# Context input transposed on the host and loaded straight into a two-slot buffer for the K and V projections

A Trainium2 kernel in raw Bass, reviewed for correctness before it was run.

## The reference

~~~python
import numpy as np
import jax
import jax.numpy as jnp
def _softmax(x, axis=-1):
    return jax.nn.softmax(x, axis=axis)
def _gelu(x):
    return jax.nn.gelu(x, approximate=True)
def _silu(x):
    return jax.nn.silu(x)
def _sigmoid(x):
    return jax.nn.sigmoid(x)
def _layernorm(x, axis=-1, eps=1e-05):
    m = jnp.mean(x, axis=axis, keepdims=True)
    v = jnp.var(x, axis=axis, keepdims=True)
    return (x - m) / jnp.sqrt(v + eps)
def _scatter_add(tgt, idx, src, axis=0):
    return tgt.at[idx].add(src)
def _segment_sum(src, seg, n):
    return jax.ops.segment_sum(src, seg, n)
kernel_name = 'mk_xattn_ffn_d1_seqx_r4_355d5a'
def setup_inputs(seed: int=0):
    np.random.seed(seed)
    _w = jnp.asarray
    def _rec_inputs():
        import jax
        import jax.numpy as jnp
        _rk = jax.random.key(seed)
        x = -0.0002928 + 1 * jax.random.normal(jax.random.fold_in(_rk, 1), (32, 128, 256), jnp.float32)
        _lenS = 128 - jax.random.randint(jax.random.fold_in(_rk, 7), (32,), 0, max(1, 128 // 4) + 1, jnp.int32)
        _lenS2 = 128 - jax.random.randint(jax.random.fold_in(_rk, 8), (32,), 0, max(1, 128 // 4) + 1, jnp.int32)
        _ctx_1024P = jax.random.normal(jax.random.fold_in(_rk, 11), (32, 16, 256), jnp.float32)
        _ctx_1024c = jax.random.dirichlet(jax.random.fold_in(_rk, 511), 0.3 * jnp.ones((16,), jnp.float32), (32, 128))
        _ctx_1024t = jnp.einsum('bsk,bkd->bsd', _ctx_1024c, _ctx_1024P)
        _ctx_1024t = _ctx_1024t * jax.lax.rsqrt(jnp.mean(jnp.square(_ctx_1024t)) + 1e-12) * 0.953939
        ctx_1024 = -1.39393e-06 + 0.999914 * (_ctx_1024t + 0.3 * jax.random.normal(jax.random.fold_in(_rk, 611), (32, 128, 256), jnp.float32))
        return (x, ctx_1024)
    x, ctx_1024 = _rec_inputs()
    def _L0_xattn_setup():
        import jax, jax.numpy as jnp
        import numpy as np
        N_HEADS = 16
        D_MODEL = 256
        D_K = D_MODEL // N_HEADS
        B, T = (2, 512)
        key = jax.random.key(seed)
        ks = jax.random.split(key, 12)
        s = 1.0 / np.sqrt(D_MODEL)
        inp = {'q': jax.random.normal(ks[0], (B, T, D_MODEL), jnp.float32), 'k': jax.random.normal(ks[1], (B, T, D_MODEL), jnp.float32), 'v': jax.random.normal(ks[2], (B, T, D_MODEL), jnp.float32), 'Wq': jax.random.normal(ks[3], (D_MODEL, D_MODEL), jnp.float32) * s, 'bq': jax.random.normal(ks[4], (D_MODEL,), jnp.float32) * s, 'Wk': jax.random.normal(ks[5], (D_MODEL, D_MODEL), jnp.float32) * s, 'bk': jax.random.normal(ks[6], (D_MODEL,), jnp.float32) * s, 'Wv': jax.random.normal(ks[7], (D_MODEL, D_MODEL), jnp.float32) * s, 'bv': jax.random.normal(ks[8], (D_MODEL,), jnp.float32) * s, 'Wo': jax.random.normal(ks[9], (D_MODEL, D_MODEL), jnp.float32) * s, 'bo': jax.random.normal(ks[10], (D_MODEL,), jnp.float32) * s, 'alpha': jnp.ones((1, N_HEADS, 1, 1), jnp.float32) * 10.0}
        return inp
    _L0_xattn_all = _L0_xattn_setup()
    _L0_xattn_in = {k: v for k, v in _L0_xattn_all.items() if k in ('Wq', 'bq', 'Wk', 'bk', 'Wv', 'bv', 'Wo', 'bo', 'alpha')}
    del _L0_xattn_all
    def _L0_ffn_setup():
        import jax, jax.numpy as jnp
        import numpy as np
        B, T, D, H, E, K = (2, 1024, 256, 1024, 8, 2)
        key = jax.random.key(seed)
        ks = jax.random.split(key, 5)
        scale = 0.02
        x = jax.random.normal(ks[0], (B, T, D), dtype=jnp.float32)
        Wr = jax.random.normal(ks[1], (D, E), dtype=jnp.float32) * scale
        W1 = jax.random.normal(ks[2], (E, D, H), dtype=jnp.float32) * scale
        b1 = jnp.zeros((E, H), dtype=jnp.float32)
        W2 = jax.random.normal(ks[3], (E, H, D), dtype=jnp.float32) * scale
        b2 = jnp.zeros((E, D), dtype=jnp.float32)
        return {'x': x, 'Wr': Wr, 'W1': W1, 'b1': b1, 'W2': W2, 'b2': b2}
    _L0_ffn_all = _L0_ffn_setup()
    _L0_ffn_in = {k: v for k, v in _L0_ffn_all.items() if k in ('Wr', 'W1', 'b1', 'W2', 'b2')}
    del _L0_ffn_all
    return {'x': x, 'ctx_1024': ctx_1024, 'L0_xattn_Wq': _L0_xattn_in['Wq'], 'L0_xattn_bq': _L0_xattn_in['bq'], 'L0_xattn_Wk': _L0_xattn_in['Wk'], 'L0_xattn_bk': _L0_xattn_in['bk'], 'L0_xattn_Wv': _L0_xattn_in['Wv'], 'L0_xattn_bv': _L0_xattn_in['bv'], 'L0_xattn_Wo': _L0_xattn_in['Wo'], 'L0_xattn_bo': _L0_xattn_in['bo'], 'L0_xattn_alpha': _L0_xattn_in['alpha'], 'L0_ffn_Wr': _L0_ffn_in['Wr'], 'L0_ffn_W1': _L0_ffn_in['W1'], 'L0_ffn_b1': _L0_ffn_in['b1'], 'L0_ffn_W2': _L0_ffn_in['W2'], 'L0_ffn_b2': _L0_ffn_in['b2']}
def reference(x, ctx_1024, L0_xattn_Wq, L0_xattn_bq, L0_xattn_Wk, L0_xattn_bk, L0_xattn_Wv, L0_xattn_bv, L0_xattn_Wo, L0_xattn_bo, L0_xattn_alpha, L0_ffn_Wr, L0_ffn_W1, L0_ffn_b1, L0_ffn_W2, L0_ffn_b2):
    import jax
    import jax.numpy as jnp
    def _L0_xattn_ref(q, k, v, Wq, bq, Wk, bk, Wv, bv, Wo, bo, alpha):
        import jax, jax.numpy as jnp
        import numpy as np
        N_HEADS = 16
        D_MODEL = 256
        D_K = D_MODEL // N_HEADS
        B, T = (2, 512)
        Bsz, Tlen, _ = q.shape
        def proj(x, W, b):
            y = x @ W + b
            return y.reshape(Bsz, Tlen, N_HEADS, D_K).transpose(0, 2, 1, 3)
        qh = proj(q, Wq, bq)
        kh = proj(k, Wk, bk)
        vh = proj(v, Wv, bv)
        scores = jnp.einsum('bhqd,bhkd->bhqk', qh, kh)
        norm_q = jnp.linalg.norm(qh, axis=-1)
        norm_k = jnp.linalg.norm(kh, axis=-1)
        D_udps = (norm_q[..., :, None] + norm_k[..., None, :]) ** 2
        D_safe = jnp.where(D_udps == 0.0, jnp.inf, D_udps)
        scores = alpha * 4.0 * scores / D_safe
        attn = jax.nn.softmax(scores, axis=-1)
        out = jnp.einsum('bhqk,bhkd->bhqd', attn, vh)
        out = out.transpose(0, 2, 1, 3).reshape(Bsz, Tlen, D_MODEL)
        return out @ Wo + bo
    def _L0_ffn_ref(x, Wr, W1, b1, W2, b2):
        import jax, jax.numpy as jnp
        import numpy as np
        B, T, D, H, E, K = (2, 1024, 256, 1024, 8, 2)
        logits = jnp.einsum('btd,de->bte', x, Wr)
        probs = jax.nn.softmax(logits, axis=-1)
        w, idx = jax.lax.top_k(probs, K)
        w = w / jnp.sum(w, axis=-1, keepdims=True)
        dispatch = jnp.sum(jax.nn.one_hot(idx, E, dtype=x.dtype) * w[..., None], axis=-2)
        h = jax.nn.gelu(jnp.einsum('btd,edh->ebth', x, W1) + b1[:, None, None, :], approximate=False)
        y = jnp.einsum('ebth,ehd->ebtd', h, W2) + b2[:, None, None, :]
        out = jnp.einsum('ebtd,bte->btd', y, dispatch)
        return out
    x = x + _L0_xattn_ref(_layernorm(x, axis=-1), ctx_1024, ctx_1024, L0_xattn_Wq, L0_xattn_bq, L0_xattn_Wk, L0_xattn_bk, L0_xattn_Wv, L0_xattn_bv, L0_xattn_Wo, L0_xattn_bo, L0_xattn_alpha)
    x = x + _L0_ffn_ref(_layernorm(x, axis=-1), L0_ffn_Wr, L0_ffn_W1, L0_ffn_b1, L0_ffn_W2, L0_ffn_b2)
    return x
_drawn_inputs = setup_inputs
def setup_inputs(seed=0):
    import zlib
    import numpy as np
    out = dict(_drawn_inputs(seed))
    spreads = {'L0_xattn_alpha': (10.0, 0.2), 'L0_ffn_b1': (0.0, 0.362), 'L0_ffn_b2': (0.0, 0.1)}
    factors = {'L0_xattn_bk': 3.395}
    for name, (base, spread) in spreads.items():
        noise = np.random.default_rng([zlib.crc32(name.encode()), seed]).standard_normal(out[name].shape)
        drawn = base * np.exp(spread * noise) if base else spread * noise
        out[name] = jnp.asarray(drawn.astype(out[name].dtype))
    for name, factor in factors.items():
        out[name] = (out[name] * factor).astype(out[name].dtype)
    return out
~~~

## The kernel before

This version passed the check below.

Parts that the change does not touch are left out, as marked.

~~~python
from contextlib import ExitStack
import numpy as np
import concourse.bass as bass
from concourse import mybir
F32, BF16, F16, I32 = mybir.dt.float32, mybir.dt.bfloat16, mybir.dt.float16, mybir.dt.int32
ALU, ACT, AX = mybir.AluOpType, mybir.ActivationFunctionType, mybir.AxisListType
P = 128
NB, D, NH, DK = 32, 256, 16, 16
NP = NB // 2
T = NB * P
DC = D // P
NE, H = 8, 1024
HC = H // P
EPS = 1e-5
TWO = 2
SLOT = TWO * P
NSLOT = 2 * T // SLOT + NE - 1
REGION = T + SLOT
REC = D + NE + 1
NSPLIT = 3
STRIP = 32
RROWS = NSPLIT * STRIP
VC = 32
X_SCALE = 2.0 ** 11
QK_SCALE = 2.0 ** 12
ONE = 1 << 23
LN2 = float(np.log(2.0))
CHAINS = {
# ... lines 29 to 46 left out
PLACE = {event: (chain, i, len(events)) for chain, events in CHAINS.items() for i, event in enumerate(events)}
TURNS = [
# ... lines 49 to 57 left out
def build(nc, ctx, io):
    (x, c, wq, bq, wk, bk, wv, bv, wo, bo, alpha, wr, w1, b1, w2, b2, out) = io
    sems = {}
    def sig(event):
        name = PLACE[event][0] if event in PLACE else event
        if name not in sems:
            sems[name] = ctx.enter_context(nc.semaphore(name))
# ... lines 65 to 70 left out
    turns = [(what, it + d, freed, (it + d) // 2 + 1 if what == "rank" else it + d + 1 if b is None else 2 * (it + d) + b + 1)
             for it in range(-1, NP + 3) for what, d, freed, b in TURNS
             if 0 <= it + d < NP and (what != "rank" or (it + d) % 2)]
    turns.append(("cnt", 0, "cnt", 1))
    place = {(what, p): i for i, (what, p, _, _) in enumerate(turns)}
    xrec_d = nc.dram_tensor("xrec", [NE * REGION + SLOT, REC], I32).ap()
    w2s_d = nc.dram_tensor("w2s", [NE, P, 2 * HC * D], F16).ap()
    def alloc(stack, name, shape, dt):
        return stack.enter_context(nc.sbuf_tensor(name, shape, dt))
    def bank(name, shape, dt):
        return ctx.enter_context(nc.psum_tensor(name, shape, dt))
# ... lines 82 to 113 left out
    gen = [bank(f"gen{i}", [P, 512], F32) for i in range(3)]
    def turn(what, p):
        return gen[place[what, p] % 3]
    def turn_free(what, p):
        i = place[what, p] - 3
        return at(turns[i][2], turns[i][3])
    def pe_turn(pe, what, p):
        if place[what, p] >= 3:
            pe.wait_ge(*turn_free(what, p))
        return turn(what, p)
    with ExitStack() as a:
        wq_sb = alloc(a, "wq_sb", [P, DC, D], F32)
        wk_sb = alloc(a, "wk_sb", [P, DC, D], F32)
        wv_sb = alloc(a, "wv_sb", [P, DC, D], F32)
        wo_sb = alloc(a, "wo_sb", [P, DC, D], F32)
        wr_sb = alloc(a, "wr_sb", [P, DC, NE], F32)
# ... lines 130 to 132 left out
        bv_sb = alloc(a, "bv_sb", [P, D], F32)
        bv_wide = alloc(a, "bv_wide", [P, DC, P], F32)
        bo_sb = alloc(a, "bo_sb", [P, D], F32)
        al = alloc(a, "al", [P, NH], F32)
        amax = alloc(a, "amax", [P, 1], F32)
        abig = alloc(a, "abig", [P, 1], I32)
        arec = alloc(a, "arec", [P, 1], I32)
        escale = alloc(a, "escale", [P, 1], F32)
        colscale = alloc(a, "colscale", [P, 2 * NH], F32)
        signs = alloc(a, "signs", [P, 2 * NH], F32)
        idf = alloc(a, "idf", [P, P], F32)
        idb = alloc(a, "idb", [P, P], BF16)
        lstrict = alloc(a, "lstrict", [P, P], BF16)
        rank8 = alloc(a, "rank8", [P, 4, NE], F32)
        padrec = alloc(a, "padrec", [P, REC], I32)
        zrow = alloc(a, "zrow", [P, D], F32)
        mhalf = alloc(a, "mhalf", [P, 1], F32)
        io8 = alloc(a, "io8", [P, 4, NE], I32)
        tok = alloc(a, "tok", [P, 1], I32)
        wl = alloc(a, "wl", [P, 2048], F32)
        wst = alloc(a, "wst", [P, 2, 2048], F16)
        wss = alloc(a, "wss", [P, 1], F32)
        wdg = alloc(a, "wdg", [P, P], F32)
        wkk = alloc(a, "wkk", [P, 1], I32)
        wsc = alloc(a, "wsc", [P, 1], I32)
        wcl = alloc(a, "wcl", [P, 1], F32)
        pair = lambda name, shape, dt: [alloc(a, f"{name}{b}", shape, dt) for b in range(2)]
        xin, cin, xn = pair("xin", [P, D], F32), pair("cin", [P, D], F32), pair("xn", [P, D], F32)
        xct = pair("xct", [P, 2 * DC, P], F32)
        norm_bufs = {name: [[alloc(a, f"{name}{b}_{k}", [P, w], F32) for k, w in (("st6", 6), ("mv", 2), ("var", 1), ("rstd", 1))]
                            for b in range(2)] for name in ("ln", "lm")}
        qk = alloc(a, "qk", [P, 2, 2 * NH, DK], F32)
        qk2 = alloc(a, "qk2", [P, 2, 2 * NH, DK], F32)
        qu = pair("qu", [P, NH, DK], F32)
        ku = pair("ku", [P, 2, 2, 4, 2, DK], F32)
        n2 = alloc(a, "n2", [P, 2, 2 * NH], F32)
        na = {k: alloc(a, f"na_{k}", [P, 2, 2 * NH], I32 if k in ("mant", "ex") else F32)
              for k in ("mant", "ex", "exf", "ln", "ah", "y", "y2", "n2y2", "rn", "coef", "r1", "r2")}
        ar = alloc(a, "ar", [P, 2, 2, RROWS], BF16)
        qt, kt = pair("qt", [P, 2, P], F32), pair("kt", [P, 2, 2, P], F32)
        aq = pair("aq", [RROWS + NSPLIT, P], BF16)
        kbr = pair("kbr", [RROWS, P], BF16)
        uk = pair("uk", [RROWS + NSPLIT, NH * P], BF16)
        vz = pair("vz", [P, 2, NH, VC], F32)
        th, tw = pair("th", [P, 1024], F32), pair("tw", [P, 2, 4, P], F32)
        tm = pair("tm", [P, 8], F32)
        mhl = pair("mhl", [P, 2, 8], BF16)
        negb = alloc(a, "negb", [P, P], BF16)
        pt = pair("pt", [P, 2, 512], F32)
        osb = alloc(a, "osb", [P, 512], F32)
        rz = alloc(a, "rz", [P, 4, 4], F32)
        on = alloc(a, "on", [P, D], F32)
        ot = alloc(a, "ot", [P, DC, P], F32)
        xres, xb = pair("xres", [P, D], F32), pair("xb", [P, D], F32)
        x1 = pair("x1", [P, D], F32)
        xn2 = pair("xn2", [P, D], F32)
        xn2t = alloc(a, "xn2t", [P, DC, P], F32)
        rec = pair("rec", [P, 4, REC], I32)
        r = {k: alloc(a, f"r_{k}", [P, 4, NE], F32)
             for k in ("l", "q", "eq", "v", "oh1", "oh2", "w1", "w2", "pos", "m1", "m2")}
        rs = {k: alloc(a, f"rs_{k}", [P, 4], F32)
              for k in ("l1", "l2", "d", "e", "vm", "sm", "v1", "v2", "pos1", "pos2")}
        hot = alloc(a, "hot", [P, 4, NE], BF16)
        acc2 = alloc(a, "acc2", [P, 4, NE], BF16)
        idx = alloc(a, "idx", [P, 2, 4], I32)
        b1r = alloc(a, "b1r", [NE * HC, P], F32)
        b1q = alloc(a, "b1q", [P, NE, HC], F32)
        b1ss = alloc(a, "b1ss", [P, NE], F32)
        def weight_tile(which, ex, part):
            if which == 1:
                return w1s[:, ex:ex + 1, part, :, :].rearrange("p o k h -> p (o k h)")
            return wst[:, part, :]
        def slot_bcast(t):
            return t[0:1, :].unsqueeze(1).to_broadcast([1, NSLOT, NE])
        def sync_program(sp):
            for dst, src in ((wq_sb, wq), (wk_sb, wk), (wv_sb, wv), (wo_sb, wo), (wr_sb, wr)):
                sp.dma_start(dst[:, :, :], src.rearrange("(k q) n -> q k n", q=P)).then_inc(sig("set_w"), 16)
            sp.dma_start(b1r[:, :], b1.rearrange("e (m q) -> (e m) q", q=P)).then_inc(sig("set_w"), 16)
            def load(b, p):
                row = (2 * p + b) * P
                if p:
                    sp.wait_ge(*at(f"xn{b}", p))
                sp.dma_start(xin[b][:, :], x[row:row + P, :]).then_inc(sig(f"ldx{b}"), 16)
                if p:
                    sp.wait_ge(*at(f"xct{b}", p))
                sp.dma_start(cin[b][:, :], c[row:row + P, :]).then_inc(sig(f"ldc{b}"), 16)
            def residual(b, p):
                if p:
                    sp.wait_ge(*at(f"xb{b}", p))
                row = (2 * p + b) * P
                sp.dma_start(xres[b][:, :], x[row:row + P, :]).then_inc(sig(f"ldr{b}"), 16)
            def load_weights(p):
                if p:
                    sp.wait_ge(*at("wlo", p))
                if p < NE:
                    src = w1[p:p + 1, :, :].rearrange("o (k q) h -> q (o k) h", q=P)
                else:
                    src = w2[p - NE:p - NE + 1, :, :].rearrange("o (k q) h -> q (o k) h", q=P)
                sp.dma_start(wl[:, :].rearrange("q (k h) -> q k h", k=DC if p < NE else HC), src).then_inc(sig("ldw"), 16)
            def store_x1(b, p):
                sp.wait_ge(*at(f"x1{b}", p + 1))
                row = (2 * p + b) * P
                sp.dma_start(out[row:row + P, :], x1[b][:, :]).then_inc(sig(f"stx{b}"), 16)
            def flat_rows(p):
                for b in range(2):
                    sp.wait_ge(*at(f"rowk{b}", p + 1))
                    if p:
                        sp.wait_ge(*at(f"su{2 * b + 1}", p))
                    for s in range(NSPLIT):
                        dst = uk[b][RROWS + s:RROWS + s + 1, :].rearrange("o (j k) -> o j k", k=P)
                        sp.dma_start(dst, kbr[b][s * STRIP:s * STRIP + NH, :]).then_inc(sig(f"flat{b}"), 16)
            def store_w2(p):
                sp.wait_ge(*at("wlo", p + 1))
                sp.dma_start(w2s_d[p - NE:p - NE + 1, :, :].rearrange("o q h -> q (o h)"),
                             wst[:, :, :].rearrange("q s h -> q (s h)")).then_inc(sig("stw"), 16)
            for it in range(-2, NP + 2):
# ... lines 249 to 265 left out
                if it == -2:
                    sp.wait_ge(*at("set_pool", 4))
                    for i in range(TWO):
                        row = NE * REGION + i * P
                        sp.dma_start(xrec_d[row:row + P, :], padrec[:, :]).then_inc(sig("set_pad"), 16)
                    sp.wait_ge(*at("set_dve", 1))
                    sp.dma_start(out[T:T + P, :], zrow[:, :]).then_inc(sig("set_pad"), 16)
            sp.wait_ge(*at("cnt_i", 1))
            for e in range(0, NE, 2):
                row = sp.value_load(cnt_i[0:1, e:e + 1], min_val=0, max_val=T)
                sp.dma_start(xrec_d[bass.ds(row + e * REGION, SLOT), :].rearrange("(i q) w -> q i w", q=P),
                             padrec[:, :].unsqueeze(1).to_broadcast([P, TWO, REC])).then_inc(sig("pad_sp"), 16)
            sp.wait_ge(*dma("pad_sp", NE // 2))
            for b in range(2):
                sp.wait_ge(*dma(f"stx{b}", NP))
            sp.wait_ge(*dma("stw", NE))
            sp.wait_ge(*dma("set_pad", TWO + 1))
        def tensor_program(pe):
            pe.wait_ge(*at("set_pool", 2))
            pe.wait_ge(*dma("set_w", 6))
            pe.transpose(gen[0][:, 0:NE * HC], b1r[:, :], idf[0:NE * HC, 0:NE * HC]).then_inc(sig("set_bt"), 1)
            pe.wait_ge(*dma("set_v", 5))
            for k in range(DC):
                ins = pe.transpose(gen[2][:, k * P:(k + 1) * P], bv_sb[:, k * P:(k + 1) * P], idf[:, :])
            ins.then_inc(sig("set_bvt"), 1)
            pe.wait_ge(*at("set_dve", 2))
            pe.wait_ge(*at("set_b", 2))
            pe.matmul(pv_ps[:, 0:NE], ones_f[:, :], b1ss[:, :], start=True, stop=True).then_inc(sig("set_bs"), 1)
            pe.wait_ge(*at("set_bv", 1))
            for k in range(DC):
                ins = pe.matmul(gen[1][:, 0:D], bv_wide[:, k, :], wo_sb[:, k, :], start=(k == 0), stop=(k == DC - 1))
            ins.then_inc(sig("set_bvo"), 1)
            pe.wait_ge(*dma("set_uk", 2 * NSPLIT - 1))
            pe.wait_ge(*at("set_b", 3))
            pe.wait_ge(*at("set_bo", 1))
            def norm(b, p):
                g = pe_turn(pe, f"xct{b}", p)
                pe.wait_ge(*at(f"xn{b}", p + 1))
                pe.wait_ge(*dma(f"ldc{b}", p + 1))
                for i, src in enumerate((xn[b], cin[b])):
                    for k in range(DC):
                        o = (DC * i + k) * P
                        ins = pe.transpose(g[:, o:o + P], src[:, k * P:(k + 1) * P], idf[:, :])
                ins.then_inc(sig(f"xct{b}"), 1)
            def project(b, p):
                pe.wait_ge(*at(f"xce{b}", p + 1))
                g = pe_turn(pe, f"qk{b}", p)
                pe.matmul(g[:, :], ones_b[0:RROWS, :], bqp[:, :], start=True, stop=False)
                for i, w in ((0, wq_sb), (1, wk_sb)):
                    for k in range(DC):
                        ins = pe.matmul(g[:, i * D:(i + 1) * D], xct[b][:, DC * i + k, :], w[:, k, :],
                                        start=False, stop=(i == 1 and k == DC - 1))
                ins.then_inc(sig(f"qk{b}"), 1)
                g = pe_turn(pe, f"v{b}", p)
                for k in range(DC):
                    ins = pe.matmul(g[:, 0:D], xct[b][:, DC + k, :], wv_sb[:, k, :], start=(k == 0), stop=(k == DC - 1))
                ins.then_inc(sig(f"v{b}"), 1)
            def rows(p):
                pe.wait_ge(*at("parts", p + 1))
                gb = pe_turn(pe, "rows_t", p)[:, :].bitcast(BF16)
                for b in range(2):
                    for i in range(2):
                        o = (2 * b + i) * P
                        ins = pe.transpose(gb[0:RROWS, o:o + P], ar[:, b, i, :], idb[:, :])
                ins.then_inc(sig("rows_t"), 1)
            def stack(b, p):
                pe.wait_ge(*at("unit", p + 1))
                g = pe_turn(pe, f"qte{b}", p)
                for k in range(2):
                    src = qu[b][:, 8 * k:8 * k + 8, :].rearrange("p h d -> p (h d)")
                    ins = pe.transpose(g[:, k * P:(k + 1) * P], src, idf[:, :])
                ins.then_inc(sig(f"stq{b}"), 1)
                g = pe_turn(pe, f"kte{b}", p)
                for k in range(2):
                    for odd in range(2):
                        o = (2 * k + odd) * P
                        src = ku[b][:, k, odd, :, :, :].rearrange("p g s d -> p (g s d)")
                        ins = pe.transpose(g[:, o:o + P], src, idf[:, :])
                ins.then_inc(sig(f"stk{b}"), 1)
            def factors(n, p):
                b, h = divmod(n, 2)
                pe.wait_ge(*at(f"rowq{b}", p + 1))
                pe.wait_ge(*dma(f"flat{b}", NSPLIT * (p + 1)))
# ... lines 349 to 367 left out
            def turned(n, i, p):
# ... lines 369 to 372 left out
                for j in range(4):
                    pe.matmul(g[:, j * P:(j + 1) * P], tw[h][:, i, j, :], idf[:, :], is_transpose=True,
                              start=(j == 0), stop=False)
                if i == 0:
                    pe.wait_ge(*at(f"ml{n}", p + 1))
                for j in range(4):
                    for part in range(2):
                        m = mhl[h][:, part, 4 * i + j:4 * i + j + 1].to_broadcast([P, P])
                        ins = pe.matmul(g[:, j * P:(j + 1) * P], m, negb[:, :], start=False, stop=(j == 3 and part == 1))
                ins.then_inc(sig(f"tt{n}" if i else f"ta{n}"), 1)
            def values(n, p):
                b, h = divmod(n, 2)
                pe.wait_ge(*at(f"ve{b}", p + 1))
                if h == 0 and 2 * p + b:
                    pe.wait_ge(*at("osb", 2 * p + b))
                for i in range(2):
# ... lines 389 to 395 left out
            def heads_back(b, p):
                g = pe_turn(pe, f"ob{b}", p)
                pe.wait_ge(*at("osb", 2 * p + b + 1))
                for q in range(4):
                    ins = pe.transpose(g[:, q * P:(q + 1) * P], osb[:, q * P:(q + 1) * P], idf[:, :])
                ins.then_inc(sig("ob"), 1)
            def turn_on(b, p):
                g = pe_turn(pe, f"oc{b}", p)
                pe.wait_ge(*at("on", 2 * p + b + 1))
                for k in range(DC):
                    ins = pe.transpose(g[:, k * P:(k + 1) * P], on[:, k * P:(k + 1) * P], idf[:, :])
                ins.then_inc(sig("oc"), 1)
            def project_out(b, p):
# ... lines 409 to 413 left out
            def turn_y(b, p):
                g = pe_turn(pe, f"xu{b}", p)
                pe.wait_ge(*at(f"y{b}", p + 1))
                for k in range(DC):
                    ins = pe.transpose(g[:, k * P:(k + 1) * P], xn2[b][:, k * P:(k + 1) * P], idf[:, :])
                ins.then_inc(sig(f"xu{b}"), 1)
            def logits(b, p):
# ... lines 421 to 425 left out
            def ranks(p):
                g = pe_turn(pe, "rank", p)
                pe.wait_ge(*at("racc", p // 2 + 1))
                pe.matmul(g[:, 0:4 * NE], lstrict[:, :], hot[:, :, :].rearrange("p b e -> p (b e)"), start=True, stop=False)
                pe.matmul(g[:, 0:4 * NE], ones_b[:, :], acc2[:, :, :].rearrange("p b e -> p (b e)"),
                          start=False, stop=True).then_inc(sig("rank"), 1)
            def weight_products(p):
                pe.wait_ge(*dma("ldw", p + 1))
# ... lines 434 to 443 left out
            for it in range(-1, NP + 3):
# ... lines 445 to 487 left out
                if 0 <= it + 1 < NP:
                    norm(0, it + 1)
                if 0 <= it - 3 < NP and it % 2 == 0:
                    ranks(it - 3)
                if 0 <= it < NP:
# ... lines 493 to 503 left out
                    values(2, it - 1)
                if 0 <= it < NP:
                    factors(1, it)
                if 0 <= it - 1 < NP:
                    heads_back(0, it - 1)
                    values(3, it - 1)
                if 0 <= it < NP:
                    stack(1, it)
                if 0 <= it - 1 < NP:
                    turn_on(0, it - 1)
                if 0 <= it + 1 < NP:
                    project(1, it + 1)
            g = pe_turn(pe, "cnt", 0)
            pe.wait_ge(*at("racc", NP // 2))
            pe.matmul(g[:, 0:NE], ones_b[:, :], acc_cnt[:, :], start=True, stop=True).then_inc(sig("cnt_ps"), 1)
        def scalar_program(act):
            for dst, src, n in ((bqk[:, 0:D], bq, RROWS), (bqk[:, D:2 * D], bk, RROWS), (bv_sb[:, :], bv, P),
                                (bo_sb[:, :], bo, P), (al[:, :], alpha, P)):
                act.dma_start(dst, src.partition_broadcast(n)).then_inc(sig("set_v"), 16)
            act.wait_ge(*at("set_pool", 2))
            for b in range(2):
                for i in range(b == 0, NSPLIT):
                    act.dma_start(uk[b][i * STRIP:(i + 1) * STRIP, :], uk[0][0:STRIP, :]).then_inc(sig("set_uk"), 16)
            act.wait_ge(*at("set_a", 6))
            def x_turned(b, p):
                act.wait_ge(*at(f"xct{b}", p + 1))
                if p:
                    act.wait_ge(*at(f"v{b}", p))
                act.activation(xct[b][:, :, :], turn(f"xct{b}", p)[:, :].rearrange("p (a t) -> p a t", t=P),
                               ACT.Copy).then_inc(sig(f"xce{b}"), 1)
            def v_out(b, p):
                act.wait_ge(*at(f"v{b}", p + 1))
                if p >= 2:
                    act.wait_ge(*at(f"pv{2 * b + 1}", p - 1))
                act.activation(vz[b][:, p % 2, :, 0:DK], turn(f"v{b}", p)[:, 0:D].rearrange("p (h d) -> p h d", d=DK),
                               ACT.Copy).then_inc(sig(f"ve{b}"), 1)
            def squares(b, p):
                act.wait_ge(*at(f"qk{b}", p + 1))
                if p:
                    act.wait_ge(*at(f"n2{b}", p))
                g = turn(f"qk{b}", p)[:, :].rearrange("p (h d) -> p h d", d=DK)
                act.activation(qk2[:, b, :, :], g, ACT.Square).then_inc(sig(f"sq{b}"), 1)
                if p:
                    act.wait_ge(*at("unit", p))
                act.activation(qk[:, b, :, :], g, ACT.Copy).then_inc(sig(f"qke{b}"), 1)
            def norm_ln(p):
                act.wait_ge(*at("mant", p + 1))
                act.activation(na["ln"][:, :, :], na["mant"][:, :, :].bitcast(F32), ACT.Ln).then_inc(sig("nln"), 1)
            def norm_exp(p):
                act.wait_ge(*at("ah", p + 1))
                act.activation(na["y"][:, :, :], na["ah"][:, :, :], ACT.Exp, scale=-1.0).then_inc(sig("ny"), 1)
            def stack(b, p):
                act.wait_ge(*at(f"stq{b}", p + 1))
                if p:
                    act.wait_ge(*at(f"su{2 * b + 1}", p))
                act.activation(qt[b][:, :, :], turn(f"qte{b}", p)[:, 0:2 * P].rearrange("p (j t) -> p j t", t=P),
                               ACT.Copy).then_inc(sig(f"qte{b}"), 1)
                act.wait_ge(*at(f"stk{b}", p + 1))
                act.activation(kt[b][:, :, :, :].rearrange("p k o t -> p (k o t)"), turn(f"kte{b}", p)[:, :],
                               ACT.Copy).then_inc(sig(f"kte{b}"), 1)
            def factors(n, p):
# ... lines 565 to 571 left out
            def turned(n, i, p):
                act.wait_ge(*at(f"tt{n}" if i else f"ta{n}", p + 1))
                if n >= 2 or p:
                    act.wait_ge(*at(f"pv{n ^ 2}", p + 1 if n >= 2 else p))
                act.activation(pt[n % 2][:, i, :], turn(f"ex{n}{i}", p)[:, :], ACT.Exp,
                               scale=escale[:, :]).then_inc(sig(f"ex{n}{i}"), 1)
            def heads_out(b, p):
# ... lines 579 to 582 left out
            def o_turned(b, p):
                act.wait_ge(*at("oc", 2 * p + b + 1))
                if 2 * p + b:
                    act.wait_ge(*at("wo", 2 * p + b))
                act.activation(ot[:, :, :], turn(f"oc{b}", p)[:, 0:D].rearrange("p (k t) -> p k t", t=P),
                               ACT.Copy).then_inc(sig("ote"), 1)
            def record_high(b, p):
# ... lines 590 to 594 left out
                if 2 * p + b:
                    act.wait_ge(*at("lg", 2 * p + b))
                act.activation(xn2t[:, :, :], turn(f"xu{b}", p)[:, 0:D].rearrange("p (k t) -> p k t", t=P),
                               ACT.Copy).then_inc(sig("xue"), 1)
            def route_exp(p):
# ... lines 600 to 607 left out
            for it in range(-1, NP + 2):
# ... lines 609 to 622 left out
                if 0 <= it + 1 < NP:
                    x_turned(1, it + 1)
                if 0 <= it - 2 < NP and it % 2:
                    route_exp(it - 2)
                if 0 <= it < NP:
# ... lines 628 to 658 left out
            for e in range(1, NE, 2):
                row = act.value_load(cnt_i[0:1, e:e + 1], min_val=0, max_val=T)
                act.dma_start(xrec_d[bass.ds(row + e * REGION, SLOT), :].rearrange("(i q) w -> q i w", q=P),
                              padrec[:, :].unsqueeze(1).to_broadcast([P, TWO, REC])).then_inc(sig("pad_act"), 16)
            act.wait_ge(*dma("pad_act", NE // 2))
        def vector_program(dve):
            steps = 0
            def step(ins):
# ... lines 667 to 669 left out
                dve.wait_ge(sig("own"), steps)
            def exponent(src, dst):
                step(dve.tensor_scalar(dst, src.bitcast(I32), 23, None, ALU.logical_shift_right))
                step(dve.tensor_scalar(dst, dst, 129.0, None, ALU.add))
                step(dve.tensor_scalar(dst, dst, 1, None, ALU.logical_shift_right))
# ... lines 675 to 709 left out
            for i in range(NSPLIT):
                row = slice(i * STRIP, i * STRIP + 1)
                dve.tensor_copy(bqt[:, :], bqk[:, :]).then_inc(sig("set_p"), 1)
                dve.wait_ge(*at("set_p", 2 * i + 2))
                dve.tensor_copy(bqp[row, :], bqt[row, :])
                dve.tensor_tensor(bqk[:, :], bqk[:, :], bqt[:, :], ALU.subtract).then_inc(sig("set_p"), 1)
                dve.wait_ge(*at("set_p", 2 * i + 3))
# ... lines 717 to 736 left out
            dve.wait_ge(*at("set_e", 2))
            def statistics(src, b, name):
                st6, mv, var, rstd = norm_bufs[name][b]
                step(dve.bn_stats(st6[:, :], src))
                step(dve.bn_aggr(mv[:, :], st6[:, :]))
                dve.tensor_scalar(var[:, :], mv[:, 1:2], EPS, 1.0 if name == "ln" else X_SCALE ** -2, ALU.add,
                                  ALU.mult).then_inc(sig(f"{name}{b}ve"), 1)
            def means(b, p):
                dve.wait_ge(*dma(f"ldx{b}", p + 1))
                if p:
                    dve.wait_ge(*at(f"xn{b}", p))
                statistics(xin[b][:, :], b, "ln")
            def squares(b, p):
                dve.wait_ge(*at(f"sq{b}", p + 1))
# ... lines 751 to 791 left out
            def rows(p):
                gb = turn("rows_t", p)[:, :].bitcast(BF16)
                dve.wait_ge(*at("rows_t", p + 1))
                for b in range(2):
# ... lines 796 to 815 left out
            def heads_back(b, p):
                m = 2 * p + b + 1
                g = turn(f"ob{b}", p)[:, :].rearrange("p (q j c) -> p q j c", q=4, j=4)
                dve.wait_ge(*at("ob", m))
                dve.reciprocal(rz[:, :, :], g[:, :, :, DK]).then_inc(sig("rz"), 1)
# ... lines 821 to 829 left out
            def residual(b, p):
                dve.wait_ge(*at("wo", 2 * p + b + 1))
                dve.wait_ge(*at(f"xb{b}", p + 1))
                if p:
                    dve.wait_ge(*dma(f"stx{b}", p))
                    dve.wait_ge(*at(f"y{b}", p))
                dve.tensor_tensor(x1[b][:, :], turn(f"wo{b}", p)[:, 0:D], xb[b][:, :], ALU.add).then_inc(sig(f"x1{b}"), 1)
                dve.wait_ge(*at(f"x1{b}", p + 1))
                statistics(x1[b][:, :], b, "lm")
            def logits(b, p):
                dve.wait_ge(*at("lg", 2 * p + b + 1))
                if p >= 2:
                    dve.wait_ge(*at("racc", p // 2))
                dve.tensor_scalar(r["l"][:, 2 * (p % 2) + b, :], turn(f"lg{b}", p)[:, 0:NE], 1.0 / X_SCALE, None,
                                  ALU.mult).then_inc(sig(f"rl_{b}"), 1)
            wide = lambda t: rs[t][:, :].unsqueeze(2).to_broadcast([P, 4, NE])
            f = lambda t: r[t][:, :, :]
            def best(src, i):
                top, oh = f"l{i}", f"oh{i}"
                step(dve.tensor_reduce(rs[top][:, :], f(src), AX.X, ALU.max))
# ... lines 850 to 897 left out
            def weight_diagonal(p):
                dve.wait_ge(*at("wgr", p + 1))
                dve.tensor_tensor(wdg[:, :], turn("wgr", p)[:, 0:P], idf[:, :], ALU.mult).then_inc(sig("wdg"), 1)
                dve.wait_ge(*at("wdg", p + 1))
                if p:
# ... lines 903 to 911 left out
            def weight_exponent(p):
                dst = k1 if p < NE else k2
                dve.wait_ge(*at("wsum", p + 1))
                dve.tensor_scalar(wcl[:, :], turn("wsum", p)[:, 0:1], 2.0 ** -60, None, ALU.max).then_inc(sig("wcl"), 1)
                dve.wait_ge(*at("wcl", p + 1))
                exponent(wcl[:, :], wkk[:, :])
# ... lines 918 to 961 left out
            dve.wait_ge(*at("cnt_ps", 1))
            dve.tensor_copy(cnt_f[:, :], turn("cnt", 0)[:, 0:NE]).then_inc(sig("cnt"), 1)
            dve.wait_ge(*at("cnt", 1))
            dve.tensor_copy(cnt_i[:, :], cnt_f[:, :]).then_inc(sig("cnt_i"), 1)
# ... lines 966 to 987 left out
        def gpsimd_program(pool):
# ... lines 989 to 994 left out
            pool.wait_ge(*at("set_pool", 1))
            for m in (idf, idb, id16):
                pool.affine_select(out=m[:, :], in_=m[:, :], compare_op=ALU.not_equal, fill=1.0, base=0,
                                   pattern=[[-1, P]], channel_multiplier=1).then_inc(sig("set_select"), 1)
# ... lines 999 to 1013 left out
            def norm(b, p):
# ... lines 1015 to 1018 left out
                if p:
                    pool.wait_ge(*at(f"xct{b}", p))
                pool.tensor_scalar(xn[b][:, :], xin[b][:, :], mv[:, 0:1], rstd[:, :], ALU.subtract,
                                   ALU.mult).then_inc(sig(f"xn{b}"), 1)
            def norm_again(b, p):
                _, mv, var, rstd = norm_bufs["lm"][b]
# ... lines 1025 to 1046 left out
            def record_low(b, p):
                pool.wait_ge(*at(f"rh{b}", p + 1))
                row = rec[p // 2 % 2][:, 2 * (p % 2) + b, :].bitcast(F16)
                pool.tensor_tensor(row[:, D:2 * D], xn2[b][:, :], row[:, 0:D], ALU.subtract).then_inc(sig(f"rl{b}"), 1)
            def units(p):
                pool.wait_ge(*at("coef", p + 1))
                for b in range(2):
                    pool.wait_ge(*at(f"qke{b}", p + 1))
                    if p:
                        pool.wait_ge(*at(f"stk{b}", p))
                    pool.tensor_tensor(qu[b][:, :, :], qk[:, b, 0:NH, :],
                                       na["coef"][:, b, 0:NH].unsqueeze(2).to_broadcast([P, NH, DK]), ALU.mult)
                    for odd in range(2):
                        of = lambda t: t.rearrange("p (k g) -> p k g", k=2)
                        ins = pool.tensor_tensor(
                            ku[b][:, :, odd, :, odd, :],
                            qk[:, b, NH + odd:2 * NH:2, :].rearrange("p (k g) d -> p k g d", k=2),
                            of(na["coef"][:, b, NH + odd:2 * NH:2]).unsqueeze(3).to_broadcast([P, 2, 4, DK]), ALU.mult)
                ins.then_inc(sig("unit"), 1)
# ... lines 1066 to 1074 left out
            for it in range(-2, NP + 3):
# ... lines 1076 to 1082 left out
                if 0 <= it < NP:
                    split_max(0, it)
                if 0 <= it - 3 < NP and it % 2 == 0:
                    scatter(it - 3)
                if 0 <= it - 1 < NP:
# ... lines 1088 to 1112 left out
    U = 8
    AHEAD = 7
    HB = 2
    QS = HC // HB
    with ExitStack() as f:
# ... lines 1118 to 1131 left out
        def sync_slots(sp):
            def load(s):
                j = s % U
                if s >= U:
                    sp.wait_ge(*dma(f"add{j}", TWO * (s // U)))
                row = sp.value_load(slot_row[0:1, s:s + 1], min_val=0, max_val=NE * REGION)
                sp.dma_start(rb[j][:, :, :], xrec_d[bass.ds(row, SLOT), :].rearrange("(i q) w -> q i w", q=P)
                             ).then_inc(sig(f"ldrec{j}"), 16)
            sp.wait_ge(*at("tables", 1))
# ... lines 1141 to 1148 left out
        def tensor_slots(pe):
# ... lines 1150 to 1159 left out
            def first_product(s, ex):
                for q in range(QS):
# ... lines 1162 to 1164 left out
                    for m in range(q * HB, (q + 1) * HB):
                        o = (m % HB) * SLOT
                        terms = [(k, wp, xp) for k in range(DC) for wp, xp in ((0, 0), (0, 1), (1, 0))]
                        for t, (k, wp, xp) in enumerate(terms):
                            w = w1s[:, bass.ds(ex, 1), wp, k, m * P:(m + 1) * P].rearrange("p o h -> p (o h)")
                            ins = pe.matmul(hbank[q][:, o:o + SLOT], w, xt[s % 2][:, xp, k, :],
                                            start=(t == 0), stop=(t == len(terms) - 1))
                    ins.then_inc(sig("mm1"), 1)
            def second_product(s, ex):
# ... lines 1174 to 1177 left out
                for i in range(TWO):
                    for m in range(HC):
                        if m % HB == 0:
                            pe.wait_ge(*at("lo", QS * s + m // HB + 1))
                        for t, (wp, hp) in enumerate(((0, 0), (0, 1), (1, 0))):
                            w = w2s[:, bass.ds(ex, 1), wp, m, :].rearrange("p o d -> p (o d)")
                            ins = pe.matmul(y[:, i, :], hs[s % 2][:, hp, m, i * P:(i + 1) * P], w,
                                            start=(m == 0 and t == 0), stop=(m == HC - 1 and t == 2))
                ins.then_inc(sig("mm2"), 1)
            pe.wait_ge(*at("tables", 1))
# ... lines 1188 to 1277 left out
                    pool.indirect_dma_start(
                        out[:, :], bass.IndirectOffsetOnAxis(ap=rb[j][:, i, D + NE:D + NE + 1], axis=0),
                        yw[s % 2][:, i, :], None, compute_op=ALU.add).then_inc(sig(f"add{j}"), 16)
            for j in range(U):
                pool.wait_ge(*dma(f"add{j}", TWO * ((NSLOT - 1 - j) // U + 1)))
        with nc.Block() as block:
            @block.tensor
            def _(eng): tensor_slots(eng)
            @block.scalar
            def _(eng): scalar_slots(eng)
            @block.vector
            def _(eng): vector_slots(eng)
            @block.gpsimd
            def _(eng): gpsimd_slots(eng)
            @block.sync
            def _(eng): sync_slots(eng)
INPUTS = ["x", "ctx_1024", "L0_xattn_Wq", "L0_xattn_bq", "L0_xattn_Wk", "L0_xattn_bk", "L0_xattn_Wv", "L0_xattn_bv",
          "L0_xattn_Wo", "L0_xattn_bo", "L0_xattn_alpha", "L0_ffn_Wr", "L0_ffn_W1", "L0_ffn_b1", "L0_ffn_W2",
          "L0_ffn_b2"]
def kernel(**inputs):
    from concourse import bacc
    from concourse.bass_utils import run_bass_kernel_spmd
    nc = bacc.Bacc("TRN2", target_bir_lowering=False, num_devices=1)
    arrays, args = {}, []
    for name in INPUTS:
        a = np.asarray(inputs[name])
        shape = (T, D) if name in ("x", "ctx_1024") else (NH,) if name == "L0_xattn_alpha" else a.shape
        arrays[name] = np.ascontiguousarray(a.reshape(shape))
        args.append(nc.dram_tensor(name, shape, F32, kind="ExternalInput").ap())
    args.append(nc.dram_tensor("out", (T + P, D), F32, kind="ExternalOutput").ap())
    with ExitStack() as ctx:
        build(nc, ctx, args)
    result = run_bass_kernel_spmd(nc, [arrays], core_ids=[0])
    return result.results[0]["out"][:T].reshape(NB, P, D)
~~~

## The change

The context is only ever used as the stationary operand of the K and V projections, so it is laid out feature-major on the host and each load lands ready for the matmul. This removes two of the four PE transposes per batch element and halves the PSUM evacuation that `x_turned` does. `cin` becomes two slots deep per batch parity, so the load of one trip can run while the previous trip's context is still in use. `xct` shrinks by the same number of bytes, so the SBUF budget does not change.

~~~diff
--- before.py
+++ after.py
@@ -156,10 +156,11 @@
         wkk = alloc(a, "wkk", [P, 1], I32)
         wsc = alloc(a, "wsc", [P, 1], I32)
         wcl = alloc(a, "wcl", [P, 1], F32)
         pair = lambda name, shape, dt: [alloc(a, f"{name}{b}", shape, dt) for b in range(2)]
-        xin, cin, xn = pair("xin", [P, D], F32), pair("cin", [P, D], F32), pair("xn", [P, D], F32)
-        xct = pair("xct", [P, 2 * DC, P], F32)
+        xin, xn = pair("xin", [P, D], F32), pair("xn", [P, D], F32)
+        cin = pair("cin", [P, 2, DC, P], F32)
+        xct = pair("xct", [P, DC, P], F32)
         norm_bufs = {name: [[alloc(a, f"{name}{b}_{k}", [P, w], F32) for k, w in (("st6", 6), ("mv", 2), ("var", 1), ("rstd", 1))]
                             for b in range(2)] for name in ("ln", "lm")}
         qk = alloc(a, "qk", [P, 2, 2 * NH, DK], F32)
         qk2 = alloc(a, "qk2", [P, 2, 2 * NH, DK], F32)
@@ -212,11 +213,11 @@
                 row = (2 * p + b) * P
                 if p:
                     sp.wait_ge(*at(f"xn{b}", p))
                 sp.dma_start(xin[b][:, :], x[row:row + P, :]).then_inc(sig(f"ldx{b}"), 16)
-                if p:
-                    sp.wait_ge(*at(f"xct{b}", p))
-                sp.dma_start(cin[b][:, :], c[row:row + P, :]).then_inc(sig(f"ldc{b}"), 16)
+                if p >= 2:
+                    sp.wait_ge(*at(f"v{b}", p - 1))
+                sp.dma_start(cin[b][:, p % 2, :, :].rearrange("q k t -> q (k t)"), c[row:row + P, :]).then_inc(sig(f"ldc{b}"), 16)
             def residual(b, p):
                 if p:
                     sp.wait_ge(*at(f"xb{b}", p))
                 row = (2 * p + b) * P
@@ -300,26 +301,24 @@
             pe.wait_ge(*at("set_bo", 1))
             def norm(b, p):
                 g = pe_turn(pe, f"xct{b}", p)
                 pe.wait_ge(*at(f"xn{b}", p + 1))
-                pe.wait_ge(*dma(f"ldc{b}", p + 1))
-                for i, src in enumerate((xn[b], cin[b])):
-                    for k in range(DC):
-                        o = (DC * i + k) * P
-                        ins = pe.transpose(g[:, o:o + P], src[:, k * P:(k + 1) * P], idf[:, :])
+                for k in range(DC):
+                    ins = pe.transpose(g[:, k * P:(k + 1) * P], xn[b][:, k * P:(k + 1) * P], idf[:, :])
                 ins.then_inc(sig(f"xct{b}"), 1)
             def project(b, p):
                 pe.wait_ge(*at(f"xce{b}", p + 1))
                 g = pe_turn(pe, f"qk{b}", p)
                 pe.matmul(g[:, :], ones_b[0:RROWS, :], bqp[:, :], start=True, stop=False)
-                for i, w in ((0, wq_sb), (1, wk_sb)):
-                    for k in range(DC):
-                        ins = pe.matmul(g[:, i * D:(i + 1) * D], xct[b][:, DC * i + k, :], w[:, k, :],
-                                        start=False, stop=(i == 1 and k == DC - 1))
+                for k in range(DC):
+                    pe.matmul(g[:, 0:D], xct[b][:, k, :], wq_sb[:, k, :], start=False, stop=False)
+                pe.wait_ge(*dma(f"ldc{b}", p + 1))
+                for k in range(DC):
+                    ins = pe.matmul(g[:, D:2 * D], cin[b][:, p % 2, k, :], wk_sb[:, k, :], start=False, stop=(k == DC - 1))
                 ins.then_inc(sig(f"qk{b}"), 1)
                 g = pe_turn(pe, f"v{b}", p)
                 for k in range(DC):
-                    ins = pe.matmul(g[:, 0:D], xct[b][:, DC + k, :], wv_sb[:, k, :], start=(k == 0), stop=(k == DC - 1))
+                    ins = pe.matmul(g[:, 0:D], cin[b][:, p % 2, k, :], wv_sb[:, k, :], start=(k == 0), stop=(k == DC - 1))
                 ins.then_inc(sig(f"v{b}"), 1)
             def rows(p):
                 pe.wait_ge(*at("parts", p + 1))
                 gb = pe_turn(pe, "rows_t", p)[:, :].bitcast(BF16)
@@ -527,10 +526,10 @@
             act.wait_ge(*at("set_a", 6))
             def x_turned(b, p):
                 act.wait_ge(*at(f"xct{b}", p + 1))
                 if p:
-                    act.wait_ge(*at(f"v{b}", p))
-                act.activation(xct[b][:, :, :], turn(f"xct{b}", p)[:, :].rearrange("p (a t) -> p a t", t=P),
+                    act.wait_ge(*at(f"qk{b}", p))
+                act.activation(xct[b][:, :, :], turn(f"xct{b}", p)[:, 0:D].rearrange("p (a t) -> p a t", t=P),
                                ACT.Copy).then_inc(sig(f"xce{b}"), 1)
             def v_out(b, p):
                 act.wait_ge(*at(f"v{b}", p + 1))
                 if p >= 2:
@@ -1301,8 +1300,10 @@
     arrays, args = {}, []
     for name in INPUTS:
         a = np.asarray(inputs[name])
         shape = (T, D) if name in ("x", "ctx_1024") else (NH,) if name == "L0_xattn_alpha" else a.shape
+        if name == "ctx_1024":
+            a = a.reshape(NB, P, DC, P).transpose(0, 3, 2, 1)
         arrays[name] = np.ascontiguousarray(a.reshape(shape))
         args.append(nc.dram_tensor(name, shape, F32, kind="ExternalInput").ap())
     args.append(nc.dram_tensor("out", (T + P, D), F32, kind="ExternalOutput").ap())
     with ExitStack() as ctx:
~~~

## The check

The check is the build for the chip, then a run in the instruction-level simulator with its race detector on. The run must end, and the outputs must be finite and agree with the reference within bounds. The ways it can end:

A. it passes
B. a data race: two accesses to the same memory (SBUF, PSUM or DRAM) that nothing orders, a PSUM bank conflict among them
C. a semaphore race: a wait that different increments can meet, or an increment or clear that is not ordered with a wait and can change what the wait sees
D. deadlock or hang: instructions wait on each other for ever, whether the build finds the cycle, the simulator stops, or the run times out
E. NaN or inf turns up in an output or on the way
F. wrong values: finite, but they differ from the reference by more than the check allows
G. a read of memory that was never written or still holds another tile's data, or an access out of bounds
H. the build refuses the kernel: no space, an operand or instruction that the hardware rules do not allow, or a check of the builder such as low-precision accumulation
I. the chip stops the program with an error

## The review, before the run

**Layout.** `a.reshape(NB, P, DC, P).transpose(0, 3, 2, 1)` takes `[n, t, k, q]` to `[n, q, k, t]`. Flattened to `(T, D)`, row `n*128+q` and column `k*128+t` hold feature `k*128+q` of token `t`. The load puts this in `cin[b][q, p%2, k, t]`. As `lhsT` it contracts over `q` against `wk_sb[:, k, :]`, which was loaded as `"(k q) n -> q k n"`. V uses the same slices. The values match the former PE transposes.

**Space and shapes.** Each `cin` grows from 1 to 2 KiB per partition and each `xct` falls from 2 to 1 KiB, a net of zero. `turn(...)[:, 0:D]` with `t=P` gives `a=2`, matching `[P, DC, P]`. Only the written half of the bank is read.

**PSUM group.** The bias matmul still opens all 512 columns with `start=True`. The q and k matmuls accumulate, and the last one carries `stop`. A wait in the middle of the group does no harm, and the turn order is unchanged.

**`xct` reuse.** `x_turned` waits for `qk{b}` at `p`. The Q matmuls are now the only readers of `xct` and precede that increment on PE, so this is safe.

**`cin` bytes.** Trip `p` overwrites the slot of trip `p-2`. `sp.wait_ge(*at(f"v{b}", p - 1))` waits for the last reader of trip `p-2`. Slot reuse is ordered.

**Deadlock.** The new SP wait is met earlier than the old `xct{b}, p`, and PE asks for `ldc` later than before. No new cycle appears.

**The `ldc{b}` semaphore (least trusted).** Both slots of one parity still increment the single semaphore `ldc{b}`. PE waits `dma(f"ldc{b}", p + 1)`, which is 16(p+1).

Before the change, load `p` waited for `xct{b}` at `p`. PE raises that only after its own wait for load `p-1`, so at most one context DMA per parity was in flight.

Now load `p` waits for two things:
- `xn{b}` at `p` covers the x row of trip `p-1`. It depends on `ldx`, not on `ldc`.
- `v{b}` at `p-1` covers context loads only up to trip `p-2`.

Neither says that context load `p-1` has landed.

The first trips show it plainly. Load 0 is issued with no wait. Load 1 skips the `v` wait because `p >= 2` is false, and it waits only for `xn{b}` = 1. That follows from `ldx{b}` = 16 and the statistics, so both `ldc{b}` DMAs may be outstanding. `project(b, 0)` waits for 16, and fifteen increments from load 0 plus one from load 1 make 16. PE can then read slot 0 before one engine's share has landed.

In steady state the wait for 16p can likewise be met by part of load `p-1` plus part of load `p`.

The Trainium skill's DMA page states this case: two DMAs in flight on one semaphore make an intermediate count ambiguous, and each in-flight slot needs its own semaphore. It also says that completion is not FIFO per issuing engine, so the shared SP queue does not repair it.

Other SP waits might order the loads by accident. `flat_rows` needs the projection of its own trip. If SP loads two trips ahead, as its loop start at -2 suggests, that is at best trip `p-2` when load `p` is issued. `project(1, it + 1)` is the last item of a PE iteration, which makes an accidental guarantee for `b=1` less likely. Part of the SP loop is not shown, so a small doubt remains.

Elsewhere a DMA semaphore is waited on as a full total (`set_w`, `set_v`), has one round outstanding (`ldw`, `flat{b}`), or exists per slot (`ldrec{j}`). `ldc{b}` is now the exception. Likely timing gives correct numbers, since load `p-1` is issued about a trip earlier. A race detector that judges by ordering should still object to the wait. Separate semaphores per parity and slot would close it.

**Numerics.** fp32 operands are unchanged.

Chances: A 17%, B 7%, C 70%, D 2%, E 0.5%, F 1.5%, G 1%, H 1%, I 0%.

Forecast: C

## The result

The version failed with a semaphore race.

~~~text
SemaphoreRace: PE (I-78) waits for semaphore $117 ldc1 >= 16, which can be met by SP (I-11655) (incremented it to 16) and also by SP (I-11666) (incremented it to 32): on hardware the wait may pass after either.
~~~

## The repair

A later version passed the same check. Against the failing version:

~~~diff
--- before.py
+++ after.py
@@ -210,19 +210,19 @@
                 sp.dma_start(dst[:, :, :], src.rearrange("(k q) n -> q k n", q=P)).then_inc(sig("set_w"), 16)
             sp.dma_start(b1r[:, :], b1.rearrange("e (m q) -> (e m) q", q=P)).then_inc(sig("set_w"), 16)
             def load(b, p):
                 row = (2 * p + b) * P
                 if p:
                     sp.wait_ge(*at(f"xn{b}", p))
                 sp.dma_start(xin[b][:, :], x[row:row + P, :]).then_inc(sig(f"ldx{b}"), 16)
                 if p >= 2:
                     sp.wait_ge(*at(f"v{b}", p - 1))
-                sp.dma_start(cin[b][:, p % 2, :, :].rearrange("q k t -> q (k t)"), c[row:row + P, :]).then_inc(sig(f"ldc{b}"), 16)
+                sp.dma_start(cin[b][:, p % 2, :, :].rearrange("q k t -> q (k t)"), c[row:row + P, :]).then_inc(sig(f"ldc{b}_{p % 2}"), 16)
             def residual(b, p):
                 if p:
                     sp.wait_ge(*at(f"xb{b}", p))
                 row = (2 * p + b) * P
                 sp.dma_start(xres[b][:, :], x[row:row + P, :]).then_inc(sig(f"ldr{b}"), 16)
             def load_weights(p):
                 if p:
                     sp.wait_ge(*at("wlo", p))
                 if p < NE:
@@ -305,19 +305,19 @@
                 for k in range(DC):
                     ins = pe.transpose(g[:, k * P:(k + 1) * P], xn[b][:, k * P:(k + 1) * P], idf[:, :])
                 ins.then_inc(sig(f"xct{b}"), 1)
             def project(b, p):
                 pe.wait_ge(*at(f"xce{b}", p + 1))
                 g = pe_turn(pe, f"qk{b}", p)
                 pe.matmul(g[:, :], ones_b[0:RROWS, :], bqp[:, :], start=True, stop=False)
                 for k in range(DC):
                     pe.matmul(g[:, 0:D], xct[b][:, k, :], wq_sb[:, k, :], start=False, stop=False)
-                pe.wait_ge(*dma(f"ldc{b}", p + 1))
+                pe.wait_ge(*dma(f"ldc{b}_{p % 2}", p // 2 + 1))
                 for k in range(DC):
                     ins = pe.matmul(g[:, D:2 * D], cin[b][:, p % 2, k, :], wk_sb[:, k, :], start=False, stop=(k == DC - 1))
                 ins.then_inc(sig(f"qk{b}"), 1)
                 g = pe_turn(pe, f"v{b}", p)
                 for k in range(DC):
                     ins = pe.matmul(g[:, 0:D], cin[b][:, p % 2, k, :], wv_sb[:, k, :], start=(k == 0), stop=(k == DC - 1))
                 ins.then_inc(sig(f"v{b}"), 1)
             def rows(p):
                 pe.wait_ge(*at("parts", p + 1))
~~~

## Which parts matter

Each of these was run through the same check:

- only the part of the repair at lines 219 to 219 (from `sp.dma_start(cin[b][:, p % 2, :, :].rearrange("q k t -> q (k t)"), c[r`) of the failing version: deadlocked ("DeadlockException: Deadlock detected! / simulate(): machine quiescent with 35 timeline(s) still parked — deadlock: /   core 0 I-10420: parked on SemWait { wait: SyncWait { sync_type: semaphore, id: 121, ant_name: Some("dve_norms"), wait_mode: sem_ge_imm, wait_value: Some(4), wait_reg: None }, receive_overhead_ns: 8 }")
- only the part of the repair at lines 314 to 314 (from `pe.wait_ge(*dma(f"ldc{b}", p + 1))`) of the failing version: deadlocked ("DeadlockException: Deadlock detected! / simulate(): machine quiescent with 35 timeline(s) still parked — deadlock: /   core 0 I-10420: parked on SemWait { wait: SyncWait { sync_type: semaphore, id: 121, ant_name: Some("dve_norms"), wait_mode: sem_ge_imm, wait_value: Some(4), wait_reg: None }, receive_overhead_ns: 8 }")

## Why

**The fault.** The change removed the only shown wait that kept two context loads of one parity from being in flight together. It left both loads on one semaphore, `ldc{b}`.

Before, `load(b, p)` waited for `xct{b}` at `p` ahead of the `cin` load. PE raised `xct{b}` in `norm(b, p - 1)` only after its own wait for load `p - 1`. Load `p` could therefore not start until the count 16p had arrived and been consumed.

After, the `cin` load is guarded by `if p >= 2: sp.wait_ge(*at(f"v{b}", p - 1))`. That orders the overwriting of each slot, since the V matmul of trip `p - 2` is the slot's last reader. It does not order load `p` after the wait for load `p - 1`.

**The message, counted out.**
- In the lines shown, `ldc1` is incremented only by the `cin` load with `b = 1`, so the increment to 16 is `p = 0` and the one to 32 is `p = 1`.
- The only wait on `ldc1` shown is `pe.wait_ge(*dma(f"ldc{b}", p + 1))` in `project`, and the value 16 is `project(1, 0)`.
- Load `p = 1` skips the `v` wait, because `p >= 2` is false. Within `load`, it follows only the wait for `xn1` at 1, on the `xin` side.
- In the lines shown, nothing makes `xn1` depend on `ldc1`, and PE's wait for `ldc1` now sits later, in `project`.

So the second load can raise `ldc1` before PE has passed its wait for 16. This is what the tool reports: the wait "can be met by" either increment.

**The repair.** The load now increments `ldc{b}_{p % 2}`, and PE waits for `p // 2 + 1` loads on that name. Trips 0 and 1 each wait for 16, on different semaphores, and trip 2 waits for 32 on the first again.

Consecutive loads on one semaphore are `p - 2` and `p`. Load `p` waits for `v{b}` at `p - 1`, which PE raises after its wait for load `p - 2`. The `v` wait that already kept a slot from being overwritten too early now orders the counts too. This is a cure and does not merely quiet the checker: each wait can be met only by its own load, and the loads may still overlap.

**The parts.** Both changed lines are needed. With only line 219 changed, SP increments the new names while PE, in `project` at `p = 0`, still waits on `ldc{b}`, which nothing raises. With only line 314 changed, PE waits on `ldc{b}_0`, which nothing raises, while SP increments `ldc{b}`. Each half alone deadlocked. The one printed parked wait, on `dve_norms`, is one of 35 timelines. Reading it as a consequence of PE being stuck is an inference, since the lines that build that name are left out.

The host transpose, the smaller `xct`, the `x_turned` wait on `qk{b}` and the two-slot `cin` stand unchanged in the passing version and are not at fault.

**Not settled.** The run stopped at `ldc1` and the value 16. Whether `ldc0` raced, and whether later trips did, depends on the SP and PE loop lines left out. Restoring a wait that puts load `p` after trip `p - 1` has consumed its own load would also order the counts, at the cost of the overlap (not run, and it would need its own check for deadlock against the SP loop).

## On a chip

It could do harm: the Trainium skill's DMA page states that the engines of one DMA raise the semaphore independently, so fifteen increments of load 0 and one of load 1 can meet the wait for 16, and that such a case was observed on trn2 to read stale partitions. Here PE could then multiply part of a `cin` slot that has not landed. No run shown measures how often the timing would allow it.

## The review in hindsight

The review forecast the right letter and named the right pair of lines. The step that decided it was the count on the first trips: "Load 1 skips the `v` wait because `p >= 2` is false, and it waits only for `xn{b}` = 1", followed by fifteen increments plus one making 16. The tool reported exactly those two loads, for `b = 1`.

It also kept two questions apart: whether the overwriting of a slot is ordered, which it is, and whether the count is ordered, which it is not. Its remedy, "Separate semaphores per parity and slot", is the repair that passed.

Its steady-state claim for later trips, and its remark that likely timing gives correct numbers, were not confirmed by any run. Neither carried the forecast.

## What to carry to other kernels

When a buffer gains a second slot so that loads can overlap, check the load's semaphore as well as its bytes: the wait that frees a slot reaches back two trips, while a shared count needs order against the previous trip. Write out the first two loads, where the reuse guards are skipped, and ask whether the second can increment before the first has been waited for. Give each in-flight slot its own semaphore, check that the next load of a slot is issued after the wait for that slot's previous load, and rename the increment and the wait together, since either half alone deadlocked here.
